# A change to a kernel

A Trainium2 kernel in raw Bass. Each change is traced through the code before it is run; then its result is given, and at the end why.

## The inputs

From the reference program:

~~~python
kernel_name = 'mk_conv_attn_hybrid_d4_conv_nhwc768_r4_2fae20'
~~~

The reference program's inputs, by name, type and shape:

~~~text
x: float32 [4, 16, 16, 192]
L0_conv_in_proj_w: float32 [192, 192]
L0_conv_conv_w: float32 [96, 1, 3, 3]
L0_conv_conv_b: float32 [96]
L0_conv_x_proj_w: float32 [4, 44, 96]
L0_conv_dt_projs_w: float32 [4, 96, 12]
L0_conv_dt_projs_b: float32 [4, 96]
L0_conv_A_logs: float32 [384, 16]
L0_conv_Ds: float32 [384]
L0_conv_out_norm_g: float32 [96]
L0_conv_out_norm_b: float32 [96]
L0_conv_out_proj_w: float32 [192, 96]
L1_conv_w_qkv: float32 [192, 576]
L1_conv_w_out: float32 [192, 192]
L2_attn_w_qkv: float32 [576, 192]
L2_attn_b_qkv: float32 [576]
L2_attn_w_proj: float32 [192, 192]
L2_attn_b_proj: float32 [192]
L2_attn_w_fc1: float32 [768, 192]
L2_attn_b_fc1: float32 [768]
L2_attn_w_fc2: float32 [192, 768]
L2_attn_b_fc2: float32 [192]
L2_attn_g1: float32 [192]
L2_attn_beta1: float32 [192]
L2_attn_g2: float32 [192]
L2_attn_beta2: float32 [192]
L2_attn_scales: float32 [13]
L2_ffn_gate_w: float32 [16, 192]
L2_ffn_w1: float32 [16, 512, 192]
L2_ffn_w2: float32 [16, 192, 512]
L2_ffn_w3: float32 [16, 512, 192]
L2_ffn_sw1: float32 [1024, 192]
L2_ffn_sw2: float32 [192, 1024]
L2_ffn_sw3: float32 [1024, 192]
L3_attn_w_qkv: float32 [192, 576]
L3_attn_b_qkv: float32 [576]
L3_attn_w_out: float32 [192, 192]
L3_attn_b_out: float32 [192]
L3_ffn_Wr: float32 [8, 192]
L3_ffn_Wi: float32 [8, 768, 192]
L3_ffn_bi: float32 [8, 768]
L3_ffn_Wo: float32 [8, 192, 768]
L3_ffn_bo: float32 [8, 192]
~~~

## The kernel

This version passes the check below. Parts that the changes do not touch are left out, as marked.

~~~python
import concourse.bass as bass
from concourse import mybir
from contextlib import ExitStack
import math
F32 = mybir.dt.float32
BF16 = mybir.dt.bfloat16
F16 = mybir.dt.float16
I16 = mybir.dt.int16
I32 = mybir.dt.int32
U32 = mybir.dt.uint32
ALU = mybir.AluOpType
ACT = mybir.ActivationFunctionType
# ... lines 13 to 17 left out
T = NB * L
C = 192
P = 128
CH = C // 2
NT = T // P
# ... lines 23 to 28 left out
    def sb(self, name, shape, dt=F32):
        return self.stack.enter_context(self.nc.sbuf_tensor(name, shape, dt))
    def ps(self, name, shape, dt=F32):
# ... lines 32 to 60 left out
    def __init__(self, ctx, pre, buffers=None):
        s = lambda n: ctx.sem(f"{pre}_{n}")
        self.stats, self.gmean, self.spread, self.gvar = s("gn_stats"), s("gn_gmean"), s("gn_spread"), s("gn_gvar")
        self.var, self.std, self.scale, self.out = s("gn_var"), s("gn_std"), s("gn_scale"), s("gn_out")
        sb = lambda n, sh: (buffers or ctx).sb(f"{pre}_{n}", sh)
# ... lines 66 to 72 left out
    def vector(self, v, src, dst, ps, ready, order=range(2 * NB)):
# ... lines 74 to 98 left out
    def tensor(self, pe, group, ps, ready=None):
# ... lines 100 to 144 left out
NG = DI // CG
KD = 4
# ... lines 147 to 155 left out
def scan_layer(nc, const, X, D):
    with ExitStack() as stack:
        ctx = Ctx(nc, stack)
# ... lines 159 to 177 left out
        ps = ctx.ps("ps_l1", [P, 8, BANK])
        d_dram = nc.dram_tensor("scan_d", (KD, DI, T), F32, kind="Internal").ap()
        S = lambda n: ctx.sem(f"l1_{n}")
# ... lines 181 to 191 left out
        stored = [S(f"stored{k}") for k in range(KD)]
# ... lines 193 to 197 left out
        turned, stats, var, std, rstd, normed, back, gate, res_ps, res = (
            S("turned"), S("stats"), S("var"), S("std"), S("rstd"), S("normed"), S("back"), S("gate"), S("res_ps"), S("res"))
        STEPS = 2 * NG
# ... lines 201 to 215 left out
        before = inner.sb("before_f", [P, P])
# ... lines 217 to 225 left out
        with nc.Block() as block:
            @block.sync
            def _(sp_):
                for h in range(2):
                    sp_.dma_start(xT[:, h, :], D["xT"][:, h, :]).then_inc(loaded_xT[h], 16)
                sp_.dma_start(group[:, :], D["group"]).then_inc(loaded_g, 16)
                for dst, src in ((w_in, "w_in"), (cw, "cw"), (cb, "cb"), (const["ident"], "ident"), (Dk, "Dk"), (gamma, "out_g"),
                                 (beta, "out_b")):
                    sp_.dma_start(dst[:], D[src]).then_inc(loaded_w, 16)
                for dst, src in ((wdt, "wdt"), (dtw, "dtw"), (dtb, "dtb"), (Alog, "Alog")):
                    sp_.dma_start(dst[:], D[src]).then_inc(loaded_p, 16)
                sp_.dma_start(qw["sc"][:], D["q_scales"].partition_broadcast(P)).then_inc(q_loaded, 16)
                for dst, src in ((wB, "wB"), (wC, "wC"), (before, "before"), (sel, "sel"), (selT, "selT"), (w_out, "w_out0")):
# ... lines 239 to 249 stand in the diff
                pool.memset(pad[:], 0.0).then_inc(cleared, 1)
                pool.memset(const["all"][:, :], 1.0).then_inc(constants, 1)
# ... lines 252 to 254 left out
            def _(v):
# ... lines 256 to 259 left out
                v.tensor_copy(const["identb"][:, :], const["ident"][:, :]).then_inc(constants, 1)
                v.tensor_copy(const["identh"][:, :], const["ident"][:, :]).then_inc(constants, 1)
# ... lines 262 to 278 left out
                v.tensor_copy(const["before"][:, :], before[:, :]).then_inc(constants, 1)
            @block.scalar
            def _(act):
                gn.scalar(act)
                act.wait_ge(loaded_w, 112)
                for n in range(PTAPS):
                    at = TAPS - PTAPS + n
                    act.activation(diag[:, n, :], const["ident"][0:DI, 0:DI], ACT.Copy, scale=cw[:, at:at + 1]).then_inc(diagonal, 1)
# ... lines 287 to 358 left out
        with nc.Block() as block:
            @block.sync
            def _(sync):
                def store(i):
                    sync.wait_ge(d_ready, i + 1)
                    sync.dma_start(d_dram[ORDER[i]], dd[:, i, :]).then_inc(stored[i], 16)
# ... lines 365 to 468 left out
            def _(act):
# ... lines 470 to 494 left out
                def integer(w, i):
# ... lines 496 to 503 left out
                    act.activation(qw[q_weights[w][1]][:, :] if i == 3 else src, src, ACT.Identity if i in (0, 3) else ACT.Relu,
                                   scale=qw["rc"][0:parts, unit:unit + 1] if i == 0 else (1.0 if i == 1 else -1.0),
# ... lines 506 to 613 left out
HE = 16
# ... lines 615 to 618 left out
PAIR = 6 * HE
NG3 = NH // HG
VPAD = 3 * 32
def neighbour_layer(nc, K, X, D):
    with ExitStack() as stack:
        ctx = Ctx(nc, stack)
# ... lines 625 to 648 left out
        ps = ctx.ps("ps_l2", [P, 8, BANK])
        S = lambda n: ctx.sem(f"l2_{n}")
# ... lines 651 to 656 left out
        o_sb, bc, inverse, normed, o_proj, added = S("o_sb"), S("bc"), S("inverse"), S("normed"), S("o_proj"), S("added")
        v_hi, p_act, p_vec, p_low = S("v_hi"), S("p_act"), S("p_vec"), S("p_low")
        lift = ctx.sb("n_lift", [P, 1])
        QS = HE ** -0.5
        ORDER = (0, 2, 1, 3)
        UNITS = 3 * NH // 2
        HEADS = NB * NH
# ... lines 664 to 667 left out
        with nc.Block() as block:
# ... lines 669 to 770 left out
            def _(act):
# ... lines 772 to 775 left out
                def take_high(i):
                    half, o = i // 4, ORDER[i % 4]
                    act.wait_ge(proj, i + 1)
                    act.activation(hi[:, o, half * BANK:(half + 1) * BANK], ps[0:CH, i if i < 4 else 2 + i % 2, :], ACT.Copy,
                                   scale=QS if o < 2 else 1.0).then_inc(high, 1)
# ... lines 781 to 983 left out
def quantised_layer(nc, K, X, D):
    with ExitStack() as stack:
        ctx = Ctx(nc, stack)
        sc, rc, wqk, wv, wp, w1, w2 = (K["q"][n] for n in ("sc", "rc", "wqk", "wv", "wp", "w1", "w2"))
        U = ctx.sb("q_U", [P, NT, C])
# ... lines 989 to 1031 left out
        ps = ctx.ps("ps_l3", [P, 8, BANK])
        S = lambda n: ctx.sem(f"l3_{n}")
# ... lines 1034 to 1038 left out
        taken, late_part, minus, unit = S("taken"), S("late_part"), S("minus"), S("unit")
# ... lines 1040 to 1042 left out
        prob, turned, turned_sb, summed, o_sb = S("prob"), S("turned"), S("turned_sb"), S("summed"), S("o_sb")
# ... lines 1044 to 1049 left out
        HEADS = NB * NH
        GROUP = NH // 2
        LAG = 10
        STEPS = HEADS + LAG + 2
# ... lines 1054 to 1056 left out
        TURN = LAG + NH + 3
# ... lines 1058 to 1061 left out
        with nc.Block() as block:
# ... lines 1063 to 1068 left out
            def _(pool):
# ... lines 1070 to 1111 left out
                for h in range(HEADS):
# ... lines 1113 to 1129 left out
                    if h >= TURN + 4 and h < TURN + 4 + 2 * NH and (h - TURN - 4) % NH < 3:
                        b, part = divmod(h - TURN - 4, NH)
# ... lines 1132 to 1380 left out
            def _(act):
# ... lines 1382 to 1400 left out
                def shift(h):
# ... lines 1402 to 1404 left out
                    act.activation(lt[:, h % 2, :, :].rearrange("p q k -> p (q k)"), ps[:, h % 2, :], ACT.Identity,
                                   scale=kf[:, K_ATTN:K_ATTN + 1], bias=kf[:, K_CENTRE:K_CENTRE + 1]).then_inc(shifted, 1)
# ... lines 1407 to 1655 left out
class Turned:
    def __init__(self, ctx):
        self.turned, self.copied = ctx.sem("uT_turned"), ctx.sem("uT_copied")
    def tensor(self, pe, use, ln, ln_use, U, ps, ident):
        for n in range(4):
            for t in range(4):
                ln.done(pe, ln_use, (n // 2) * 4 + t)
                mm = pe.transpose(ps[0:CH, n, t * P:(t + 1) * P], U[:, (n // 2) * 4 + t, (n % 2) * CH:(n % 2 + 1) * CH],
                                  ident[:, :])
            mm.then_inc(self.turned, 1)
    def scalar(self, act, use, uT, ps):
        for n in range(4):
            act.wait_ge(self.turned, 4 * use + n + 1)
# ... lines 1669 to 1671 left out
CA = P
CB = C - CA
XS = 16.0
WS = 256.0
BS = 2 * P
XW = 3 * P
# ... lines 1678 to 1683 stand in the diff
def expert_layer(nc, K, X, D, ln, pre, use, routed, tiles, gated, R, out=None):
    WU = 2 if gated else 1
    NU = WU * tiles * P
    ND = tiles * C
    PAIRS = tiles // 2
    BANKS = 4 // WU
    NR = NT * routed
    UNIT = 1 / (XS * WS)
    plan = []
    sets = 0
    if gated:
        plan += [Block("shared", q, 0) for q in range(4)]
        sets = 1
    FIRST = len(plan)
    ROUTED = routed + OVER
    plan += [Block("routed", n, sets + n) for n in range(ROUTED)]
    sets += ROUTED
    if gated:
        plan += [Block("shared", q, sets) for q in range(4)]
        sets += 1
    STEPS = len(plan)
# ... lines 1705 to 1709 left out
    begins = [min(b for b in range(STEPS) if plan[b].wset == w) for w in range(sets)]
    ends = [max(b for b in range(STEPS) if plan[b].wset == w) for w in range(sets)]
    NST = 4
    DIRECT = 2 if gated else 3
    EARLY = (FIRST + DIRECT) * PAIRS
# ... lines 1715 to 1721 stand in the diff
        ga = ctx.sb(f"{pre}_ga", [CA, 2, routed], F16)
        gb = ctx.sb(f"{pre}_gb", [2 * CB, 2, routed], F16)
        iota = ctx.sb(f"{pre}_iota", [P, routed])
        first = ctx.sb(f"{pre}_first", [P, routed])
        slots1 = ctx.sb(f"{pre}_slots1", [P, BS], F16)
        seat = ctx.sb(f"{pre}_seat", [P, NT, routed])
        hot = ctx.sb(f"{pre}_hot", [P, 2, NT, BS], F16)
# ... lines 1729 to 1731 left out
        besti = ctx.sb(f"{pre}_besti", [P, NT, 8], U32)
# ... lines 1733 to 1744 left out
        slot = ctx.sb(f"{pre}_slot", [P, 2 * NT], U32)
# ... lines 1746 to 1748 left out
        st_a = [ctx.sb(f"{pre}_sta{a}", [CA, NU]) for a in range(NST)]
        st_b = [ctx.sb(f"{pre}_stb{a}", [2 * CB, NU]) for a in range(NST)]
        st_d = [ctx.sb(f"{pre}_std{a}", [P, ND]) for a in range(NST)]
        wa_hi = [ctx.sb(f"{pre}_wa_hi{a}", [CA, NU], F16) for a in range(2)]
        wa_lo = [ctx.sb(f"{pre}_wa_lo{a}", [CA, NU], F16) for a in range(2)]
        wb_hi = [ctx.sb(f"{pre}_wb_hi{a}", [2 * CB, NU], F16) for a in range(2)]
        wb_lo = [ctx.sb(f"{pre}_wb_lo{a}", [2 * CB, NU], F16) for a in range(2)]
# ... lines 1756 to 1768 stand in the diff
        ps = ctx.ps(f"ps_{pre}", [P, 8, BANK])
        half_bank = lambda n: ps[:, n, 0:PARTS_X * P].bitcast(F16)
        S = lambda n: ctx.sem(f"{pre}_{n}")
# ... lines 1772 to 1779 stand in the diff
        scattered = [S(f"scattered{a}") for a in range(2)]
        comb_turned, comb_sb, bias_ps, bias_added = S("comb_turned"), S("comb_sb"), S("bias_ps"), S("bias_added")
        hi_ab, hi_d, lo_ab, lo_d = S("hi_ab"), S("hi_d"), S("lo_ab"), S("lo_d")
        early_high = S("early_high")
        turned, turned_sb, up, activated, h_full, h_high, h_done, down, taken, added = (
            S("turned"), S("turned_sb"), S("up"), S("activated"), S("h_full"), S("h_high"), S("h_done"), S("down"),
            S("taken"), S("added"))
        gathered = [S(f"gathered{t}") for t in range(NT)]
# ... lines 1788 to 1792 left out
        shared_before = lambda b: sum(p.kind == "shared" for p in plan[:b])
        routed_before = lambda b: sum(p.kind == "routed" for p in plan[:b])
        with nc.Block() as block:
            @block.sync
            def _(sync):
                def load(w):
                    a = w % NST
                    if w >= NST:
                        sync.wait_ge(lo_ab, 2 * (w - NST + 1))
                        sync.wait_ge(lo_d, w - NST + 1)
                    expert, late = source(w)
                    if late is None:
                        rows = lambda n: slice(expert * n, (expert + 1) * n)
                    else:
                        if late == 0:
                            sync.wait_ge(placed, 2)
                        pick_up = sync.value_load(who[0:1, late:late + 1], min_val=0, max_val=routed - 1)
                        rows = lambda n: ds(pick_up * n, n)
                    sync.dma_start(st_a[a][:, :], D[f"{pre}_ua"][rows(CA), :]).then_inc(w_in[a], 16)
                    for half in range(2):
                        sync.dma_start(st_b[a][half * CB:(half + 1) * CB, :], D[f"{pre}_ub"][rows(CB), :]).then_inc(w_in[a], 16)
                    sync.dma_start(st_d[a][:, :], D[f"{pre}_dn"][rows(P), :]).then_inc(w_in[a], 16)
                    if not gated:
                        if w >= 4:
                            sync.wait_ge(activated, tiles * (w - 3))
                        sync.dma_start(bias[:, w % 4, :], D[f"{pre}_b"][rows(P), :]).then_inc(b_in[w % 4], 16)
                def load_rows(n):
# ... lines 1820 to 1833 stand in the diff
                    sync.dma_start(bo[:, :], D[f"{pre}_bo"]).then_inc(loaded, 16)
# ... lines 1835 to 1840 stand in the diff
                    while ahead < sets and begins[ahead - NST] <= b - 1:
                        load(ahead)
# ... lines 1843 to 1853 stand in the diff
                        sync.dma_start(out[t * P:(t + 1) * P, :], X[:, t, :]).then_inc(out_done, 16)
                    sync.wait_ge(out_done, 16 * NT)
            @block.gpsimd
            def _(pool):
                def high(k):
                    b, q = divmod(k, PAIRS)
# ... lines 1860 to 1865 left out
                    src = h32[:, k % 3, :] if gated else act_out[:, k % 3, :]
                    pool.tensor_copy(h_hi[:, b % 2, q, :], src).then_inc(h_high, 1)
# ... lines 1868 to 1874 stand in the diff
                    if n >= 2:
# ... lines 1876 to 1903 stand in the diff
                ln.vector(v, use, X, U, 1e-5)
# ... lines 1905 to 1913 stand in the diff
                for q in (1, 3):
                    v.wait_ge(dense_turned, q + 1)
                    v.tensor_copy(xd[:, q, :, :].rearrange("p a t -> p (a t)"), half_bank(q)).then_inc(dense_sb, 1)
                def split_up(w):
                    a = w % 2
                    v.wait_ge(hi_ab, 2 * w + 1)
                    v.scalar_tensor_tensor(wa_lo[a][:, :], st_a[w % NST][:, :], WS, wa_hi[a][:, :], ALU.mult, ALU.subtract).then_inc(lo_ab, 1)
                    v.wait_ge(hi_ab, 2 * w + 2)
                    v.scalar_tensor_tensor(wb_lo[a][:, :], st_b[w % NST][:, :], WS, wb_hi[a][:, :], ALU.mult, ALU.subtract).then_inc(lo_ab, 1)
                def split_down(w):
                    a = w % 2
                    v.wait_ge(hi_d, w + 1)
                    v.scalar_tensor_tensor(wd_lo[a][:, :], st_d[w % NST][:, :], WS, wd_hi[a][:, :], ALU.mult, ALU.subtract).then_inc(lo_d, 1)
# ... lines 1927 to 1932 left out
                def low(k):
# ... lines 1934 to 1939 left out
                    v.tensor_tensor(h_lo[:, b % 2, q, :], src, h_hi[:, b % 2, q, :], ALU.subtract).then_inc(h_done, 1)
                def take_shared(b):
                    q = plan[b].arg
# ... lines 1943 to 1948 left out
                def combine(q):
                    v.wait_ge(added, shared_before(STEPS) - NT // 2 + 1 + q)
# ... lines 1951 to 1962 stand in the diff
                if gated:
                    step(v.tensor_reduce(mx[:, :], lp, AX.X, ALU.max))
                    step(v.tensor_tensor(lg[:], lp, spread(mx[:, :]), ALU.subtract))
# ... lines 1966 to 1997 left out
                def one_hot(n):
                    if n >= 2:
                        v.wait_ge(turned, n - 1)
# ... lines 2001 to 2053 left out
                if plan[STEPS - 1].kind == "shared":
                    take_shared(STEPS - 1)
                    v.wait_ge(added, shared_before(STEPS))
# ... lines 2057 to 2071 left out
            def _(act):
                def split_up(w):
                    a = w % 2
                    act.wait_ge(w_in[w % NST], 16 * WD * (w // NST + 1))
                    if w >= 2:
                        act.wait_ge(up, PAIRS * (ends[w - 2] + 1))
                    act.activation(wa_hi[a][:, :], st_a[w % NST][:, :], ACT.Copy, scale=WS).then_inc(hi_ab, 1)
                    act.activation(wb_hi[a][:, :], st_b[w % NST][:, :], ACT.Copy, scale=WS).then_inc(hi_ab, 1)
                def split_down(w):
# ... lines 2081 to 2084 left out
                    act.activation(wd_hi[a][:, :], st_d[w % NST][:, :], ACT.Copy, scale=WS).then_inc(hi_d, 1)
                ln.scalar(act, use)
                act.wait_ge(loaded, LOADS)
                act.activation(ga[:, 0, :], ga_f[:, :], ACT.Copy, scale=WS).then_inc(gate_hi, 1)
                act.activation(gb[:, 0, :], gb_f[:, :], ACT.Copy, scale=WS).then_inc(gate_hi, 1)
# ... lines 2090 to 2097 stand in the diff
                split_up(0)
                if gated:
                    act.wait_ge(route, 2)
                    act.activation(lg[:], lg[:], ACT.Exp, scale=UNIT).then_inc(route_act, 1)
# ... lines 2102 to 2104 left out
                def turn_rows(b):
                    n = plan[b].arg
                    act.wait_ge(turned, n + 1)
                    if b >= 2:
                        act.wait_ge(up, PAIRS * (b - 1))
                    if n < DIRECT:
                        act.activation(xt[n % 2][:, 0:2, :].rearrange("p a t -> p (a t)"), ps[:, 4, :], ACT.Copy)
                        act.activation(xt[n % 2][:, 2, :], ps[:, 5, 0:BS], ACT.Copy).then_inc(turned_sb, 1)
                        return
                    act.activation(xt[n % 2][:, :, :].rearrange("p a t -> p (a t)"), half_bank(4 + n % 2), ACT.Copy).then_inc(turned_sb, 1)
# ... lines 2115 to 2123 stand in the diff
                for b in range(STEPS):
                    w = plan[b].wset
                    if ends[w] == b and w + 1 < sets:
                        split_up(w + 1)
                    for q in range(PAIRS):
                        k = b * PAIRS + q
# ... lines 2130 to 2132 left out
                        if gated:
                            act.activation(act_out[:, k % 3, :], ps[:, 2 * (k % 2), :], ACT.Silu, scale=UNIT).then_inc(activated, 1)
                        else:
                            act.wait_ge(b_in[w % 4], 16 * (w // 4 + 1))
                            for i in range(2):
                                act.activation(act_out[:, k % 3, i * BS:(i + 1) * BS], ps[:, k % 4, i * BS:(i + 1) * BS], ACT.Gelu, scale=UNIT,
# ... lines 2139 to 2150 left out
                    if b + 1 < STEPS and plan[b + 1].kind == "routed":
                        turn_rows(b + 1)
                    if b >= 1 and plan[b - 1].kind == "routed":
                        take(b - 1)
                if plan[STEPS - 1].kind == "routed":
                    take(STEPS - 1)
            @block.tensor
            def _(pe):
                keep_busy(pe, K, ps[:, 7, :], 15)
                for q in range(4):
                    pe.wait_ge(row_lo, 2 * (q // 2 + 1))
                    pe.wait_ge(row_hi, 2 * (q // 2 + 1))
# ... lines 2163 to 2169 stand in the diff
                for t in range(NT):
                    out = ps[:, 6, t * routed:(t + 1) * routed]
                    rows = lambda part: xd[:, t // 2, part, (t % 2) * P:(t % 2 + 1) * P]
# ... lines 2173 to 2179 left out
                def turn(b):
                    n = plan[b].arg
                    if n < DIRECT:
                        pe.wait_ge(hot_ready, NT * (n + 1))
                        pe.wait_ge(turned_sb, n)
# ... lines 2185 to 2194 stand in the diff
                        pe.wait_ge(turned_sb, n - 1)
# ... lines 2196 to 2202 stand in the diff
                    a = w % 2
                    if begins[w] == b:
                        pe.wait_ge(lo_ab, 2 * w + 2)
                    if plan[b].kind == "routed":
                        pe.wait_ge(turned_sb, plan[b].arg + 1)
                        x = xt[plan[b].arg % 2]
                    else:
                        x = xd[:, plan[b].arg, :, :]
                    for q in range(PAIRS):
                        k = b * PAIRS + q
# ... lines 2213 to 2226 left out
                def down_block(b):
# ... lines 2228 to 2230 left out
                    pe.wait_ge(h_done, (b + 1) * PAIRS)
                    if b >= 2:
                        if plan[b - 2].kind == "routed":
                            pe.wait_ge(taken, plan[b - 2].arg + 1)
# ... lines 2235 to 2270 left out
                if not gated:
                    pe.wait_ge(picked, 2)
                    pe.wait_ge(activated, 2 * STEPS * PAIRS)
                    pe.wait_ge(turned_sb, ROUTED)
# ... lines 2275 to 2287 left out
GU = GT * P
GD = GT * C
# ... lines 2290 to 2296 stand in the diff
class LastWeights:
    def __init__(self, ctx):
# ... lines 2299 to 2315 left out
    def load(self, sync, D, w):
        if w >= 5:
            sync.wait_ge(self.lo_done, {5: 3, 6: 6, 7: 18}[w])
        a, b, d = self.raw(w)
        sync.dma_start(a, D["g_ua"][w * CA:(w + 1) * CA, :]).then_inc(self.w_in[w], 16)
        for half in range(2):
            sync.dma_start(b[half * CB:(half + 1) * CB, :], D["g_ub"][w * CB:(w + 1) * CB, :]).then_inc(self.w_in[w], 16)
        sync.dma_start(d, D["g_dn"][w * P:(w + 1) * P, :]).then_inc(self.w_in[w], 16)
# ... lines 2324 to 2327 left out
    def high(self, act, n):
# ... lines 2329 to 2333 left out
        act.activation(hi, src, ACT.Copy, scale=WS).then_inc(self.hi_done, 1)
# ... lines 2335 to 2338 left out
def last_layer(nc, K, X, D, ln, use, R, out):
# ... lines 2340 to 2342 left out
    with ExitStack() as stack:
        ctx = Ctx(nc, stack)
        front = ctx.sb("g_front", [P, 2 * NT * C])
        U = front[:, 0:NT * C].rearrange("p (t c) -> p t c", c=C)
        xd = front[:, NT * C:2 * NT * C].bitcast(F16).rearrange("p (q a t) -> p q a t", q=4, a=PARTS_X)
        got = front[:, :].rearrange("p (t j c) -> p t j c", t=NT, j=2)
        U16 = ctx.sb("g_U16", [P, 2, NT, GX], F16)
        row_of = ctx.sb("g_row_of", [P, G_DIRECT, 2], F16)
# ... lines 2351 to 2358 left out
        hot = ctx.sb("g_hot", [P, G_DIRECT, NT, P], F16)
# ... lines 2360 to 2374 left out
        slot = ctx.sb("g_slot", [P, 2 * NT], U32)
# ... lines 2376 to 2381 left out
        xg = [ctx.sb(f"g_xg{a}", [P, XW + 2], F16) for a in range(G_X)]
# ... lines 2383 to 2386 left out
        o_sb = ctx.sb("g_o", [P, G_O, C])
# ... lines 2388 to 2390 left out
        ps = ctx.ps("ps_g", [P, 8, BANK])
        half_bank = lambda n: ps[:, n, 0:PARTS_X * P].bitcast(F16)
        S = lambda n: ctx.sem(f"g_{n}")
        loaded, gate_hi, gate_sb = S("loaded"), S("gate_hi"), S("gate_sb")
        x_in = [S(f"x_in{a}") for a in range(G_X)]
        d_in = [S(f"d_in{a}") for a in range(3)]
        sent = [S(f"sent{a}") for a in range(G_O)]
        named, second, direct_rows = S("named"), S("second"), S("direct_rows")
        row_hi, row_lo, dense_turned, dense_sb = S("row_hi"), S("row_lo"), S("dense_turned"), S("dense_sb")
        logits, route, route_act, top = S("logits"), S("route"), S("route_act"), S("top")
        picked, ranked, placed = S("picked"), S("ranked"), S("placed")
        scattered = [S(f"scattered{a}") for a in range(2)]
        comb_turned, comb_sb, bias_ps, bias_added = S("comb_turned"), S("comb_sb"), S("bias_ps"), S("bias_added")
        hot_ready, up_copied, early_high = S("hot_ready"), S("up_copied"), S("early_high")
        turned, turned_sb, up, activated, h_high, h_done, down, taken = (
            S("turned"), S("turned_sb"), S("up"), S("activated"), S("h_high"), S("h_done"), S("down"), S("taken"))
        gathered = [S(f"gathered{t}") for t in range(NT)]
        combined, out_done = S("combined"), S("out_done")
        counts = ps[:, 6, NR:NR + GE]
        with nc.Block() as block:
            @block.sync
            def _(sync):
# ... lines 2413 to 2423 left out
                def load_down(d):
                    if d == 0:
                        sync.wait_ge(placed, 2)
                        sync.wait_ge(R.lo_done, 3 * GE)
# ... lines 2428 to 2434 left out
                for j in range(2):
                    sync.dma_start(U16[:, j, :, XW:GX], D["g_rows"][:, j, :, :]).then_inc(named, 16)
# ... lines 2437 to 2442 left out
                for a in range(G_O):
                    sync.wait_ge(sent[a], 16 * ((G_BLOCKS + G_O - 1 - a) // G_O))
                for t in range(NT):
                    sync.dma_start(got[:, t, :, :], K["scratch_o"][2 * t * P:2 * (t + 1) * P, :].rearrange("(p j) c -> p j c", j=2)
                                   ).then_inc(gathered[t], 16)
# ... lines 2448 to 2452 left out
            def _(pool):
                def scatter(n):
                    j, t = divmod(n, NT)
                    if n >= 2:
                        pool.wait_ge(scattered[n % 2], 16 * (n // 2))
                    pool.indirect_dma_start(out=K["scratch_g"][:, :],
                                            out_offset=bass.IndirectOffsetOnAxis(ap=slot[:, n:n + 1], axis=0),
                                            in_=U16[:, j, t, :], in_offset=None).then_inc(scattered[n % 2], 16)
                def send(b):
                    pool.wait_ge(taken, b + 1)
                    if b == 0:
                        pool.wait_ge(direct_rows, 16)
                    row = row_of[:, b, :] if b < G_DIRECT else xg[b % G_X][:, XW:XW + 2]
# ... lines 2466 to 2472 stand in the diff
                pool.wait_ge(second, 1)
                pool.wait_ge(named, 32)
                for n in range(2 * NT):
                    scatter(n)
                gone = 0
                for k in range(EARLY, 2 * G_BLOCKS):
# ... lines 2479 to 2483 left out
                    while g == 1 and gone < min(b, (3 * (b - G_DIRECT) + 4) // 2):
                        send(gone)
                        gone += 1
                send(G_BLOCKS - 1)
            @block.vector
            def _(v):
                step = Chain(v, route)
                ln.vector(v, use, X, U, 1e-5)
                for n in range(2):
                    at = slice(n * NT // 2, (n + 1) * NT // 2)
                    v.wait_ge(row_hi, 2 * n + 1)
                    v.scalar_tensor_tensor(U16[:, 0, at, CA:2 * CA], U[:, at, 0:CA], XS, U16[:, 0, at, 0:CA], ALU.mult, ALU.subtract).then_inc(row_lo, 1)
                    v.wait_ge(row_hi, 2 * n + 2)
                    v.scalar_tensor_tensor(U16[:, 0, at, C + CA:2 * C], U[:, at, CA:C], XS, U16[:, 0, at, 2 * CA:C + CA], ALU.mult, ALU.subtract).then_inc(row_lo, 1)
                v.wait_ge(gate_hi, 2)
                v.scalar_tensor_tensor(ga[:, 1, :], ga_f[:, :], WS, ga[:, 0, :], ALU.mult, ALU.subtract).then_inc(gate_sb, 1)
                v.scalar_tensor_tensor(gb[:, 1, :], gb_f[:, :], WS, gb[:, 0, :], ALU.mult, ALU.subtract).then_inc(gate_sb, 1)
# ... lines 2501 to 2503 left out
                def low(k):
# ... lines 2505 to 2509 left out
                    v.tensor_tensor(h_lo[:, b % 2, g, :], act_out[:, k % 3, :], h_hi[:, b % 2, g, :], ALU.subtract).then_inc(h_done, 1)
# ... lines 2511 to 2772 left out
def attention_layer(nc, K, X, D, ln, tr, use, R):
    with ExitStack() as stack:
        ctx = Ctx(nc, stack)
        U = ctx.sb("a_U", [P, NT, C])
# ... lines 2777 to 2791 left out
        ps = ctx.ps("ps_l5", [P, 8, BANK])
        S = lambda n: ctx.sem(f"l5_{n}")
        loaded, biased, proj, evac, vals, v_sb = S("loaded"), S("biased"), S("proj"), S("evac"), S("vals"), S("v_sb")
        scores, peak, expd, norm, normed, turned, turned_sb, out_ps, out_sb, res_ps, res = (
            S("scores"), S("peak"), S("expd"), S("norm"), S("normed"), S("turned"), S("turned_sb"), S("out_ps"), S("out_sb"),
            S("res_ps"), S("res"))
        with nc.Block() as block:
# ... lines 2799 to 2852 left out
            def _(act):
# ... lines 2854 to 2860 left out
                for o in range(4):
                    for half in range(NHALF):
                        n = 2 * o + half
                        act.wait_ge(proj, n + 1)
                        act.activation(qk[:, o, half * BANK:(half + 1) * BANK], ps[0:CH, n % 4, :], ACT.Identity,
                                       scale=C ** -0.5 if o < 2 else 1.0, bias=bqk[:, o:o + 1]).then_inc(evac, 1)
# ... lines 2867 to 2889 left out
            def _(pe):
# ... lines 2891 to 2911 left out
                for n in range(NB + 3):
# ... lines 2913 to 2921 left out
                    if 1 <= n <= NB:
# ... lines 2923 to 2930 left out
                        mm.then_inc(turned, 1)
# ... lines 2932 to 2953 left out
def program(nc, D, out):
    with ExitStack() as stack:
        ctx = Ctx(nc, stack)
# ... lines 2957 to 2964 stand in the diff
                   "wqk": ctx.sb("q_wqk", [CH, 2 * 6 * P], BF16), "wv": ctx.sb("q_wv", [CH, 2 * C], BF16),
                   "wp": ctx.sb("q_wp", [CH, 2 * C]), "w1": ctx.sb("q_w1", [CH, 2 * FF], BF16),
                   "w2": ctx.sb("q_w2", [P, FT * C], BF16), "quantised": ctx.sem("q_quantised")},
             "scratch_clear": ctx.sem("scratch_clear"), "zero": ctx.sb("zero", [P, XW], F16)}
# ... lines 2969 to 2975 left out
        R = LastWeights(ctx)
        if LAYERS > 3:
            expert_layer(nc, K, X, D, ln, "m", 0, 16, 4, True, R)
# ... lines 2979 to 2985 left out
def _layouts(i):
# ... lines 2987 to 3015 left out
    row = np.arange(PAIR)
    head, part, e = row // (3 * HE), row // HE % 3, row % HE
    picks = []
    for at in range(3):
# ... lines 3020 to 3022 left out
    for at in range(3):
# ... lines 3024 to 3028 left out
    slot = np.arange(P)
# ... lines 3030 to 3074 left out
    o["iota"] = con(np.tile(np.arange(16, dtype=np.float32), (P, 1)))
    ch = np.arange(CH)
    p = np.arange(P)
    f = lambda a: con(a.astype(np.float32))
    o["group"] = f((ch[:, None] // 6 == ch[None, :] // 6) / np.float32(6))
    o["selT"] = f((ch[:, None, None] == CG * np.arange(NG)[None, :, None] + p[None, None, :] % CG).transpose(2, 1, 0))
    o["sel"] = f(ch[:, None, None] == CG * np.arange(NG)[None, :, None] + p[None, None, :] % CG)
    o["ident"] = f(np.eye(P))
    o["before"] = f(p[:, None] < p[None, :])
    o["slots1"] = con(np.tile(np.arange(1, BS + 1, dtype=np.float16), (P, 1)))
    o["g_first"] = con(np.tile(P * np.arange(GE, dtype=np.float32), (P, 1)))
# ... lines 3086 to 3092 stand in the diff
    near = (np.arange(HW)[None, :] >= start[:, None]) & (np.arange(HW)[None, :] < start[:, None] + HK)
    i, j = np.divmod(np.arange(T) % L, HW)
    one = np.arange(HW)
# ... lines 3096 to 3098 left out
def kernel(**inputs):
# ... lines 3100 to 3104 left out
    D = {n: nc.dram_tensor(f"in_{n}", a.shape, mybir.dt.from_np(a.dtype), kind="ExternalInput").ap()
# ... lines 3106 to 3110 left out
~~~

## The check

Each version is built for the chip and then run in the instruction-level simulator with its race detector on. The run must end, and the outputs must be finite and agree with the reference within bounds. A version can fail by a data race, a semaphore race, a deadlock, NaN or inf, wrong values, a read of memory that it has not written, or a refusal by the build. The simulator fills memory that was never written with NaN and refuses most reads of bytes that still belong to an earlier tile.

## Change 1, to the kernel above

~~~diff
--- before.py
+++ after.py
@@ -239,11 +239,12 @@
                     sp_.dma_start(dst[:], D[src]).then_inc(loaded_s, 16)
                 sp_.dma_start(X[:, :, :], D["x"].rearrange("(t p) c -> p t c", p=P)).then_inc(loaded_s, 16)
                 sp_.wait_ge(zeroed, 1)
-                sp_.dma_start(const["scratch_x"].rearrange("(p n) c -> p n c", p=P),
+                sp_.dma_start(const["scratch_x"][:, 0:XW].rearrange("(p n) c -> p n c", p=P),
                               const["zero"][:, :].unsqueeze(1).broadcast_to([P, SLOTS // P, XW])).then_inc(const["scratch_clear"], 16)
                 sp_.dma_start(const["scratch_g"][:, 0:XW].rearrange("(p n) c -> p n c", p=P),
                               const["zero"][:, :].unsqueeze(1).broadcast_to([P, G_BLOCKS, XW])).then_inc(const["scratch_clear"], 16)
-                sp_.dma_start(const["scratch_g"][:, XW:XW + 4], D["g_spare"]).then_inc(const["scratch_clear"], 16)
+                sp_.dma_start(const["scratch_g"][:, XW:XW + 4], D["g_spare"][0:G_BLOCKS * P, :]).then_inc(const["scratch_clear"], 16)
+                sp_.dma_start(const["scratch_x"][:, XW:XW + 4], D["g_spare"]).then_inc(const["scratch_clear"], 16)
             @block.gpsimd
             def _(pool):
                 pool.memset(const["zero"][:, :], 0.0).then_inc(zeroed, 1)
@@ -1678,6 +1679,9 @@
 PARTS_X = 3
 OVER = (2 * T - 2) // BS
 SLOTS = (16 + OVER) * BS
+M_X = 5
+M_O = 4
+GX = XW + 32
 class Block:
     def __init__(self, kind, arg, wset):
         self.kind, self.arg, self.wset = kind, arg, wset
@@ -1715,7 +1719,8 @@
     with ExitStack() as stack:
         ctx = Ctx(nc, stack)
         U = ctx.sb(f"{pre}_U", [P, NT, C])
-        U16 = ctx.sb(f"{pre}_U16", [P, NT, XW], F16)
+        U16 = ctx.sb(f"{pre}_U16", [P, 2, NT, GX], F16)
+        row_of = ctx.sb(f"{pre}_row_of", [P, 2, DIRECT, 2], F16)
         xd = ctx.sb(f"{pre}_xd", [P, 4, PARTS_X, BS], F16)
         ga_f = ctx.sb(f"{pre}_ga_f", [CA, routed])
         gb_f = ctx.sb(f"{pre}_gb_f", [2 * CB, routed])
@@ -1756,13 +1761,13 @@
         wd_hi = [ctx.sb(f"{pre}_wd_hi{a}", [P, ND], F16) for a in range(2)]
         wd_lo = [ctx.sb(f"{pre}_wd_lo{a}", [P, ND], F16) for a in range(2)]
         bias = ctx.sb(f"{pre}_bias", [P, 4, tiles])
-        xg = [ctx.sb(f"{pre}_xg{a}", [P, 2, XW], F16) for a in range(3)]
+        xg = [ctx.sb(f"{pre}_xg{a}", [P, 2, XW + 2], F16) for a in range(M_X)]
         xt = [ctx.sb(f"{pre}_xt{a}", [P, PARTS_X, BS], F16) for a in range(2)]
         act_out = ctx.sb(f"{pre}_act", [P, 3, BANK])
         h32 = ctx.sb(f"{pre}_h32", [P, 3, BANK])
         h_hi = ctx.sb(f"{pre}_h_hi", [P, 2, PAIRS, BANK], F16)
         h_lo = ctx.sb(f"{pre}_h_lo", [P, 2, PAIRS, BANK], F16)
-        o_sb = ctx.sb(f"{pre}_o", [P, 2, 2, C])
+        o_sb = ctx.sb(f"{pre}_o", [P, M_O, 2, C])
         got = ctx.sb(f"{pre}_got", [P, NT, 2, C])
         bo = ctx.sb(f"{pre}_bo", [routed, C])
         combT = ctx.sb(f"{pre}_combT", [routed, T])
@@ -1772,8 +1777,9 @@
         loaded, gate_hi, gate_sb = S("loaded"), S("gate_hi"), S("gate_sb")
         w_in = [S(f"w_in{a}") for a in range(NST)]
         b_in = [S(f"b_in{a}") for a in range(4)]
-        x_in = [S(f"x_in{a}") for a in range(3)]
-        stored = [S(f"stored{a}") for a in range(2)]
+        x_in = [S(f"x_in{a}") for a in range(M_X)]
+        sent = [S(f"sent{a}") for a in range(M_O)]
+        named, second, direct_rows = S("named"), S("second"), S("direct_rows")
         row_hi, row_lo, dense_turned, dense_sb = S("row_hi"), S("row_lo"), S("dense_turned"), S("dense_sb")
         logits, route, route_act, top = S("logits"), S("route"), S("route_act"), S("top")
         picked, ranked, placed = S("picked"), S("ranked"), S("placed")
@@ -1820,14 +1826,15 @@
                     if n == DIRECT:
                         for a in range(2):
                             sync.wait_ge(scattered[a], 16 * NT)
-                    if n >= DIRECT + 3:
-                        sync.wait_ge(turned, n - 2)
-                    sync.dma_start(xg[n % 3][:, :, :], K["scratch_x"][n * BS:(n + 1) * BS, :].rearrange("(i p) c -> p i c", p=P)
-                                   ).then_inc(x_in[n % 3], 16)
-                def store(n):
-                    sync.wait_ge(taken, n + 1)
-                    sync.dma_start(K["scratch_y"][n * BS:(n + 1) * BS, :].rearrange("(i p) c -> p i c", p=P),
-                                   o_sb[:, n % 2, :, :]).then_inc(stored[n % 2], 16)
+                    if n >= DIRECT + M_X:
+                        sync.wait_ge(turned, n - M_X + 1)
+                        sync.wait_ge(sent[(n - M_X) % M_O], 32 * ((n - M_X) // M_O + 1))
+                    sync.dma_start(xg[n % M_X][:, :, :], K["scratch_x"][n * BS:(n + 1) * BS, 0:XW + 2].rearrange("(i p) c -> p i c", p=P)
+                                   ).then_inc(x_in[n % M_X], 16)
+                    if n == DIRECT:
+                        for i in range(2):
+                            sync.dma_start(row_of[:, i, :, :], K["scratch_x"][0:DIRECT * BS, XW:XW + 2].rearrange(
+                                "(d i p) c -> i p d c", i=2, p=P)[i]).then_inc(direct_rows, 16)
                 for dst, src in ((ga_f, f"{pre}_ga"), (gb_f, f"{pre}_gb"), (iota, "iota"), (first, "first")):
                     sync.dma_start(dst[:], D[src][:, 0:dst.shape[1]]).then_inc(loaded, 16)
                 if not gated:
@@ -1835,6 +1842,8 @@
                 sync.dma_start(slots1[:, :], D["slots1"]).then_inc(loaded, 16)
                 for w in range(NST):
                     load(w)
+                for j in range(2):
+                    sync.dma_start(U16[:, j, :, XW:GX], D["g_rows"][:, j, :, :]).then_inc(named, 16)
                 clear_last(sync, K)
                 ahead = NST
                 for b in range(-2, STEPS + 2):
@@ -1843,11 +1852,14 @@
                         ahead += 1
                     if 0 <= b + 2 < STEPS and plan[b + 2].kind == "routed" and plan[b + 2].arg >= DIRECT:
                         load_rows(plan[b + 2].arg)
-                    if 0 <= b - 2 < STEPS and plan[b - 2].kind == "routed":
-                        store(plan[b - 2].arg)
-                        if plan[b - 2].arg == ROUTED - 1:
-                            for n in range(2):
-                                R.load(sync, D, n)
+                    if 0 <= b - 2 < STEPS and plan[b - 2].kind == "routed" and plan[b - 2].arg == ROUTED - 1:
+                        for a in range(M_O):
+                            sync.wait_ge(sent[a], 32 * ((ROUTED + M_O - 1 - a) // M_O))
+                        for t in range(NT):
+                            sync.dma_start(got[:, t, :, :], K["scratch_y"][2 * t * P:2 * (t + 1) * P, :].rearrange("(p j) c -> p j c", j=2)
+                                           ).then_inc(gathered[t], 16)
+                        for n in range(2):
+                            R.load(sync, D, n)
                 if out is not None:
                     for t in range(NT):
                         sync.wait_ge(combined, min(2 * t + 3, 2 * NT))
@@ -1868,7 +1880,7 @@
                 def scatter(n):
                     j, t = divmod(n, NT)
                     if n == 0:
-                        pool.wait_ge(K["scratch_clear"], 48)
+                        pool.wait_ge(K["scratch_clear"], 64)
                         pool.wait_ge(row_lo, 4)
                         pool.wait_ge(row_hi, 4)
                         pool.wait_ge(placed, 1)
@@ -1876,28 +1888,25 @@
                         pool.wait_ge(scattered[n % 2], 16 * (n // 2))
                     pool.indirect_dma_start(out=K["scratch_x"][:, :],
                                             out_offset=bass.IndirectOffsetOnAxis(ap=slot[:, n:n + 1], axis=0),
-                                            in_=U16[:, t, :], in_offset=None).then_inc(scattered[n % 2], 16)
-                def gather(t, j):
-                    if t == 0 and j == 0:
-                        for n in range(2):
-                            pool.wait_ge(stored[n], 16 * ((ROUTED + 1 - n) // 2))
-                    pool.indirect_dma_start(out=got[:, t, j, :], out_offset=None, in_=K["scratch_y"][:, :],
-                                            in_offset=bass.IndirectOffsetOnAxis(ap=slot[:, j * NT + t:j * NT + t + 1], axis=0)
-                                            ).then_inc(gathered[t], 16)
-                BACK = {STEPS * PAIRS - 5: 1, STEPS * PAIRS - 4: 3, STEPS * PAIRS - 3: 5, STEPS * PAIRS - 2: 8, STEPS * PAIRS - 1: 11}
-                moved = 0
-                back = 0
+                                            in_=U16[:, j, t, :], in_offset=None).then_inc(scattered[n % 2], 16)
+                def send(n):
+                    pool.wait_ge(taken, n + 1)
+                    if n == 0:
+                        pool.wait_ge(direct_rows, 32)
+                    for i in range(2):
+                        row = row_of[:, i, n, :] if n < DIRECT else xg[n % M_X][:, i, XW:XW + 2]
+                        pool.indirect_dma_start(out=K["scratch_y"][:, :],
+                                                out_offset=bass.IndirectOffsetOnAxis(ap=row.bitcast(U32), axis=0),
+                                                in_=o_sb[:, n % M_O, i, :], in_offset=None).then_inc(sent[n % M_O], 16)
+                pool.wait_ge(second, 1)
+                pool.wait_ge(named, 32)
+                for n in range(2 * NT):
+                    scatter(n)
                 for k in range(EARLY, STEPS * PAIRS):
-                    while moved < 2 * NT:
-                        scatter(moved)
-                        moved += 1
-                    while back < BACK.get(k, 0):
-                        gather(back // 2, back % 2)
-                        back += 1
                     high(k)
-                while back < 2 * NT:
-                    gather(back // 2, back % 2)
-                    back += 1
+                    if k % PAIRS == PAIRS - 1:
+                        for n in range(routed_before(k // PAIRS - 1), routed_before(k // PAIRS)):
+                            send(n)
             @block.vector
             def _(v):
                 step = Chain(v, route)
@@ -1905,9 +1914,9 @@
                 for n in range(2):
                     at = slice(n * NT // 2, (n + 1) * NT // 2)
                     v.wait_ge(row_hi, 2 * n + 1)
-                    v.scalar_tensor_tensor(U16[:, at, CA:2 * CA], U[:, at, 0:CA], XS, U16[:, at, 0:CA], ALU.mult, ALU.subtract).then_inc(row_lo, 1)
+                    v.scalar_tensor_tensor(U16[:, 0, at, CA:2 * CA], U[:, at, 0:CA], XS, U16[:, 0, at, 0:CA], ALU.mult, ALU.subtract).then_inc(row_lo, 1)
                     v.wait_ge(row_hi, 2 * n + 2)
-                    v.scalar_tensor_tensor(U16[:, at, C + CA:2 * C], U[:, at, CA:C], XS, U16[:, at, 2 * CA:C + CA], ALU.mult, ALU.subtract).then_inc(row_lo, 1)
+                    v.scalar_tensor_tensor(U16[:, 0, at, C + CA:2 * C], U[:, at, CA:C], XS, U16[:, 0, at, 2 * CA:C + CA], ALU.mult, ALU.subtract).then_inc(row_lo, 1)
                 v.wait_ge(gate_hi, 2)
                 v.scalar_tensor_tensor(ga[:, 1, :], ga_f[:, :], WS, ga[:, 0, :], ALU.mult, ALU.subtract).then_inc(gate_sb, 1)
                 v.scalar_tensor_tensor(gb[:, 1, :], gb_f[:, :], WS, gb[:, 0, :], ALU.mult, ALU.subtract).then_inc(gate_sb, 1)
@@ -1951,12 +1960,13 @@
                     for j in range(2):
                         for t in (2 * q, 2 * q + 1):
                             if j == 0:
-                                v.wait_ge(gathered[t], 32)
+                                v.wait_ge(gathered[t], 16)
                             else:
                                 v.wait_ge(combined, 4 * q + 1 + t % 2)
                             v.scalar_tensor_tensor(X[:, t, :], got[:, t, j, :], wts[:, t, j:j + 1], X[:, t, :], ALU.mult, ALU.add
                                                    ).then_inc(combined, 1)
                 split_up(0)
+                v.tensor_copy(U16[:, 1, :, 0:XW], U16[:, 0, :, 0:XW]).then_inc(second, 1)
                 v.wait_ge(logits, 1)
                 lp = ps[:, 6, 0:NR].rearrange("p (t e) -> p t e", t=NT)
                 spread = lambda a: a.unsqueeze(2).broadcast_to([P, NT, routed])
@@ -2090,8 +2100,8 @@
                 for n in range(2):
                     at = slice(n * NT // 2, (n + 1) * NT // 2)
                     ln.done(act, use, (n + 1) * NT // 2 - 1)
-                    act.activation(U16[:, at, 0:CA], U[:, at, 0:CA], ACT.Copy, scale=XS).then_inc(row_hi, 1)
-                    act.activation(U16[:, at, 2 * CA:C + CA], U[:, at, CA:C], ACT.Copy, scale=XS).then_inc(row_hi, 1)
+                    act.activation(U16[:, 0, at, 0:CA], U[:, at, 0:CA], ACT.Copy, scale=XS).then_inc(row_hi, 1)
+                    act.activation(U16[:, 0, at, 2 * CA:C + CA], U[:, at, CA:C], ACT.Copy, scale=XS).then_inc(row_hi, 1)
                 for q in (0, 2):
                     act.wait_ge(dense_turned, q + 1)
                     act.activation(xd[:, q, :, :].rearrange("p a t -> p (a t)"), half_bank(q), ACT.Copy).then_inc(dense_sb, 1)
@@ -2115,9 +2125,9 @@
                 def take(b):
                     n = plan[b].arg
                     act.wait_ge(down, b + 1)
-                    if n >= 2:
-                        act.wait_ge(stored[n % 2], 16 * (n // 2))
-                    act.activation(o_sb[:, n % 2, :, :], ps[:, 6 + b % 2, :].rearrange("p (i c) -> p i c", i=2)[:, :, 0:C], ACT.Copy,
+                    if n >= M_O:
+                        act.wait_ge(sent[n % M_O], 32 * (n // M_O))
+                    act.activation(o_sb[:, n % M_O, :, :], ps[:, 6 + b % 2, :].rearrange("p (i c) -> p i c", i=2)[:, :, 0:C], ACT.Copy,
                                    scale=1 / WS).then_inc(taken, 1)
                 if plan[0].kind == "routed":
                     turn_rows(0)
@@ -2163,7 +2173,7 @@
                     for part in range(PARTS_X):
                         for i in range(2):
                             mm = pe.transpose(half_bank(q)[:, part * BS + i * P:part * BS + (i + 1) * P],
-                                              U16[:, 2 * q + i, part * P:(part + 1) * P], K["identh"][:, :])
+                                              U16[:, 0, 2 * q + i, part * P:(part + 1) * P], K["identh"][:, :])
                     mm.then_inc(dense_turned, 1)
                 pe.wait_ge(dense_sb, 4)
                 pe.wait_ge(gate_sb, 2)
@@ -2185,10 +2195,10 @@
                         for part in range(PARTS_X):
                             out = ps[:, 4 + part // 2, (part % 2) * BS:(part % 2 + 1) * BS]
                             for t in range(NT):
-                                mm = pe.matmul(out, U16[:, t, part * P:(part + 1) * P], hot[:, n % 2, t, :], start=(t == 0), stop=(t == NT - 1))
+                                mm = pe.matmul(out, U16[:, 0, t, part * P:(part + 1) * P], hot[:, n % 2, t, :], start=(t == 0), stop=(t == NT - 1))
                         mm.then_inc(turned, 1)
                         return
-                    pe.wait_ge(x_in[n % 3], 16 * ((n - DIRECT) // 3 + 1))
+                    pe.wait_ge(x_in[n % M_X], 16 * ((n - DIRECT) // M_X + 1))
                     if n == DIRECT:
                         pe.wait_ge(turned_sb, n)
                     elif n >= 2:
@@ -2196,7 +2206,7 @@
                     for part in range(PARTS_X):
                         for i in range(2):
                             mm = pe.transpose(half_bank(4 + n % 2)[:, part * BS + i * P:part * BS + (i + 1) * P],
-                                              xg[n % 3][:, i, part * P:(part + 1) * P], K["identh"][:, :])
+                                              xg[n % M_X][:, i, part * P:(part + 1) * P], K["identh"][:, :])
                     mm.then_inc(turned, 1)
                 def up_block(b):
                     w = plan[b].wset
@@ -2290,7 +2300,6 @@
 G_OVER = (2 * T - 2) // P
 G_BLOCKS = GE + G_OVER
 G_DIRECT = 6
-GX = XW + 32
 G_O = 7
 G_X = 8
 G_TRIO = 3 * P
@@ -2466,7 +2475,7 @@
                     pool.indirect_dma_start(out=K["scratch_o"][:, :],
                                             out_offset=bass.IndirectOffsetOnAxis(ap=row.bitcast(U32), axis=0),
                                             in_=o_sb[:, b % G_O, :], in_offset=None).then_inc(sent[b % G_O], 16)
-                pool.wait_ge(K["scratch_clear"], 48)
+                pool.wait_ge(K["scratch_clear"], 64)
                 pool.wait_ge(row_lo, 4)
                 pool.wait_ge(row_hi, 4)
                 pool.wait_ge(placed, 1)
@@ -2957,8 +2966,8 @@
         X = ctx.sb("X", [P, NT, C])
         K = {"ident": ctx.sb("ident", [P, P]), "identb": ctx.sb("identb", [P, P], BF16), "identh": ctx.sb("identh", [P, P], F16),
              "before": ctx.sb("before", [P, P], BF16), "all": ctx.sb("all", [P, P], BF16),
-             "scratch_x": nc.dram_tensor("scratch_x", (SLOTS, XW), F16, kind="Internal").ap(),
-             "scratch_y": nc.dram_tensor("scratch_y", (SLOTS, C), F32, kind="Internal").ap(),
+             "scratch_x": nc.dram_tensor("scratch_x", (SLOTS, GX), F16, kind="Internal").ap(),
+             "scratch_y": nc.dram_tensor("scratch_y", (2 * T + SLOTS, C), F32, kind="Internal").ap(),
              "scratch_g": nc.dram_tensor("scratch_g", (G_BLOCKS * P, GX), F16, kind="Internal").ap(),
              "scratch_o": nc.dram_tensor("scratch_o", (2 * T + G_BLOCKS * P, C), F32, kind="Internal").ap(),
              "q": {"sc": ctx.sb("q_sc", [P, 13]), "rc": ctx.sb("q_rc", [P, 13]), "steps": ctx.sb("q_steps", [P, 4]),
@@ -3086,7 +3095,7 @@
     row = 2 * (P * np.arange(NT, dtype=np.uint32)[None, :] + p.astype(np.uint32)[:, None])
     row = np.stack([row, row + 1], axis=1)[..., None]
     o["g_rows"] = con(np.concatenate([row, np.zeros((P, 2, NT, (GX - XW) // 2 - 1), np.uint32)], axis=3)).view(np.float16)
-    row = 2 * T + np.arange(G_BLOCKS * P, dtype=np.uint32)
+    row = 2 * T + np.arange(SLOTS, dtype=np.uint32)
     o["g_spare"] = con(np.stack([row, np.zeros_like(row)], axis=1)).view(np.float16)
     o["first"] = con(np.tile(BS * np.arange(16, dtype=np.float32), (P, 1)))
     start = np.clip(np.arange(HW) - HK // 2, 0, HW - HK)
~~~

### Trace

1. Hunks in order.
- Scan sync: the `scratch_x` zero fill is limited to `0:XW`, `g_spare` is sliced for `scratch_g`, and a fourth `scratch_clear` DMA fills `scratch_x[:, XW:XW+4]`.
- `M_X = 5`, `M_O = 4`; `GX` moves up.
- `U16` becomes `[P, 2, NT, GX]`; `row_of` is new; `xg` has 5 slots of width `XW+2`; `o_sb` has 4 slots.
- Semaphores: five `x_in`, four `sent`, `named`, `second`, `direct_rows`; `stored` goes.
- `load_rows`: new waits, wider rows, `row_of` loads; `store` goes.
- Sync loads `g_rows` into `U16[:, j, :, XW:GX]`; `got` comes from plain DMAs after the `sent` waits.
- Pool: `scratch_clear` 64, scatter from `U16[:, j, t, :]`, `send` replaces `gather`.
- Vector: `U16[:, 0]` indexing, `gathered` 16, a copy into `U16[:, 1]`.
- Act and PE: indexing, `take` waits on `sent`, `x_in` modulo 5.
- Last layer waits 64; DRAM shapes grow; `g_spare` has `SLOTS` rows.

2. Constants. `range(4)` shared blocks of two tiles and `scattered ... 16 * NT` give NT = 8, T = 1024. OVER = 2046 // 256 = 7, SLOTS = 5888. For the call `"m", 0, 16, 4, True`: PAIRS = 2, FIRST = 4, ROUTED = 23, STEPS = 31, DIRECT = 2, EARLY = 12. Routed block n is plan step n + 4; steps 27 to 30 are shared. G_OVER = 15, so `G_BLOCKS * P` fits inside 5888 rows for any GE up to 31, and the router width is 16 at most by `iota`.

3. `scratch_clear`: four DMAs give 64, and both waiters now ask for 64. Only the full total meets it. The `scratch_x` fills cover disjoint columns, `0:384` and `384:388`. Columns 388 to 415 stay unwritten in empty slots, but `load_rows` reads only `0:XW + 2` and `row_of` reads `XW:XW + 2`.

4. Space per partition. `U16` goes from 6144 to 13312 bytes, `xg` from 4608 to 7720, `o_sb` from 3072 to 6144. Growth is about 13.4 KiB. Several tiles and `LastWeights` are left out, so the total cannot be formed; this remains a build risk.

5. The copy into `U16[:, 1]`. Vector writes the low halves with `scalar_tensor_tensor(U16[:, 0, at, CA:2 * CA], ...).then_inc(row_lo, 1)` and the same for `C + CA:2 * C`. The new line `v.tensor_copy(U16[:, 1, :, 0:XW], U16[:, 0, :, 0:XW])` reads them on the same engine. Is that read ordered after those writes? The Trainium skill's "VectorE: DVE Perf Modes" states that the drain does not make a same-engine read-after-write safe, and that a semaphore or an intervening op removes the stale read. Ops do intervene, but a semaphore edge is the stronger closure. Before the copy stands `v.wait_ge(dense_turned, q + 1)` for q = 1, 3, so vector waits for `dense_turned >= 4`. PE increments that on the q = 3 transposes, issued after `pe.wait_ge(row_lo, 2 * (q // 2 + 1))` = 4 and `row_hi` = 4. The chain covers all four vector writes and all four scalar writes. PE only reads `U16[:, 0]` alongside the copy.

6. Scatter. Pool waits `second` 1 and `named` 32, then at n = 0 `row_lo`, `row_hi`, `placed`. `named` comes from two DMAs, waited at their total. The source row is 416 wide, as is `scratch_x`; columns `0:384` come from compute and `384:416` from `g_rows`, shape `(P, 2, NT, 32)` in f16. All bytes are written. The `named` DMAs follow `load(0..3)` in the sync stream, which carry no wait since w < NST.

7. `row_of`. At n = DIRECT sync first waits both `scattered` at 128, then reads 512 rows of `scratch_x`. The pattern `(d i p) c -> i p d c` at `[i]` is `[128, 2, 2]`, matching `row_of[:, i, :, :]`. `send(0)` waits `direct_rows` 32, the total of two DMAs. `row_of[:, i, n, :]` sits at byte 8i + 4n within the tile; `xg[:, i, 384:386]` at 768 or 1540. Both are multiples of 4, and the same bitcast form appears in `last_layer`. `load_rows(2)` is issued at b = 4, after loads of sets whose waits are unchanged.

8. Send schedule. After `high(k)` for odd k, with B = k // 2, pool sends `range(routed_before(B - 1), routed_before(B))`. B = 6: `range(1, 2)`, so the first send is n = 1? `routed_before(5)` counts `plan[:5]`, which holds steps 0 to 4 and one routed block, n = 0. `routed_before(6)` = 2. So the range is (1, 2) and `send(1)` is first. Earlier B would give `send(0)`: B = 5 gives `range(routed_before(4), routed_before(5))` = `range(0, 1)`. B = 5 means k = 11, but the loop is `for k in range(EARLY, STEPS * PAIRS)` with EARLY = (4 + 2) * 2 = 12. k = 11 is never visited. `send(0)` is never issued.

9. Check of step 8 at the far end. In general block B sends n = B − 5: B = 7 sends 2, B = 27 sends 22 (`routed_before(26)` = 22, `routed_before(27)` = 23), B = 28 to 30 send nothing. Sent blocks are 1 to 22; block 0 is missing. The printed diff covers the pool body from `send` to `@block.vector`, with no other call to `send`.

10. Consequence for `sent[0]`. `take` for n = 4 runs `act.wait_ge(sent[n % M_O], 32 * (n // M_O))`, that is `sent[0] >= 32`. Slot 0 is incremented only by `send(0)`, `send(4)`, `send(8)` and so on. With `send(0)` absent, the first increments would come from `send(4)`, which begins with `pool.wait_ge(taken, n + 1)` = 5. `taken` reaches 5 only through `take` of n = 4, which is blocked. Scalar waits on pool, pool waits on scalar. Sync also stalls: `load_rows(5)` passes (5 < 7), `load_rows(7)` needs `sent[2] >= 32`, which comes, and `load_rows(9)` needs `sent[0] >= 64`, which does not. The final wait `sent[0] >= 32 * 6` = 192 could never be met either, as only five sends remain.

11. Is a race met before the stall? The wait `direct_rows >= 32` stands under `if n == 0` in `send`, so it vanishes with `send(0)`. `send(1)` has 1 < DIRECT and reads `row_of[:, i, 1, :]` after `high(13)` and `taken >= 2`. Does any chain order the sync DMAs into `row_of` before this read? No other instruction waits on `direct_rows`. The `row_of` DMAs are issued after the `xg[2]` load, and the Trainium skill's "DMA: Bandwidth & Descriptors" says completion is not FIFO per issuing engine; `x_in[2]` tells nothing about them, and later `x_in` completions neither. `high(13)` belongs to step 6, routed n = 2, which follows `turn` of n = 2 and hence `x_in[2] >= 16`, so the `row_of` DMAs have been issued or are about to be. The read is therefore unordered against a DMA write on every schedule, and `send(1)` precedes the block at `take(4)`: it needs only `taken >= 2`.

12. Remaining places. `gathered[t]` now has one DMA and waits 16. `x_in` for n = 2, 7, 12 waits 16, 32, 48 on slot 2. `xg` reuse waits both `turned` and `sent`. Spare rows `2T + slot` are unique and within `2T + SLOTS`. The ungated call, if any, is left out.

13. Weighing. Both faults follow from the lost `send(0)`. The deadlock at `take(4)` is certain if the run gets that far. Earlier, `send(1)` reads `row_of` with no wait on `direct_rows`, an unordered SBUF write and read that the race detector should meet first. A build refusal for space is possible but unproven. The forecast is a data race on `row_of` at `send(1)`, with the deadlock next in rank.

Verdict before the run: it fails with a data race (chance of passing: 3 in 100).

### Result

The version deadlocked.

~~~text
DeadlockException: Deadlock detected!
simulate(): machine quiescent with 8 timeline(s) still parked — deadlock:
  Core 0: ACT waits for PL, PL waits for ACT.
  Core 0: ACT is stuck at I-8966 (Activation, kernel.py:2130): m_sent0 (Sem126) is 0 and must be >= 32. PL I-7876 (DMACopy, kernel.py:1898) would add 16, but comes 1 instruction after I-7875, where PL is stuck; 9 more instructions would add to it.
  Core 0: PL is stuck at I-7875 (RegisterMove, just before kernel.py:1898): m_taken (Sem197) is 4 and must be >= 5. ACT I-8966 (Activation, kernel.py:2130) would add 1, but ACT is stuck at it; 18 more instructions would add to it.
  Core 0: SP is stuck at I-7442 (DMACopy, kernel.py:1817): m_lo_d (Sem207) is 7 and must be >= 8. DVE I-8424 (TensorScalarPtr, kernel.py:1935) would add 1, but comes 4 instructions after I-8417, where DVE is stuck; 17 more instructions would add to it.
  Core 0: DVE is stuck at I-8417 (TensorScalarPtr, kernel.py:1929): m_hi_ab (Sem102) is 16 and must be >= 17. ACT I-8969 (Activation, kernel.py:2088) would add 1, but comes 2 instructions after I-8966, where ACT is stuck; 33 more instructions would add to it.
  Core 0: PE is stuck at I-10279 (EventSemaphore, just before kernel.py:2231): m_lo_ab (Sem208) is 16 and must be >= 18. DVE I-8417 (TensorScalarPtr, kernel.py:1929) would add 1, but DVE is stuck at it; 33 more instructions would add to it.
~~~

## Trying a fix

Steps 8 and 10 found this: `m_sent0` is 0 and must be >= 32 because `send(0)` is never issued, while PL holds `m_taken` 4 below 5. A running counter must supply it. The ungated form would also lose `send(1)` and the last block, so a closing loop covers that.

~~~diff
--- before.py
+++ after.py
@@ -1903,9 +1903,14 @@
                 for n in range(2 * NT):
                     scatter(n)
+                gone = 0
                 for k in range(EARLY, STEPS * PAIRS):
                     high(k)
                     if k % PAIRS == PAIRS - 1:
-                        for n in range(routed_before(k // PAIRS - 1), routed_before(k // PAIRS)):
-                            send(n)
+                        while gone < routed_before(k // PAIRS):
+                            send(gone)
+                            gone += 1
+                while gone < ROUTED:
+                    send(gone)
+                    gone += 1
             @block.vector
             def _(v):
~~~

After `high(13)` the pool issues `send(0)` and `send(1)`, then one block per step to `send(22)`. `send(0)` restores the `direct_rows` wait before any read of `row_of`, and six sends bring `sent[0]` to 192. `take(4)` comes later than those sends, so no cycle is seen. The first run already showed that the build and its space hold. What remains is a fault later in the run, in the `got` loads, the left-out `clear_last` or the last layer. Chance of passing: 88 in 100.

The patched version passed the check.

The run confirms that the running counter clears the deadlock; the patched version was not run on a chip. The patch cures the fault and gives up nothing of the change. The forecast's "`take(4)` comes later than those sends" is false of the six: it needs `send(0)` alone, and `send(4)` to `send(20)` follow it. The closing loop issues nothing in the printed gated call with 16 experts; whether the program also makes an ungated call is not printed, so the run is not shown to exercise that loop.

## Why change 1 failed

The rule that decides the case is that a reuse wait which counts a fixed amount per block, here 32 from two DMAs, needs an issue of every earlier block of that slot. It comes from `act.wait_ge(sent[n % M_O], 32 * (n // M_O))`, which is met only if each earlier block of the slot was sent. Before the change the sync loop ran from b = -2 to STEPS + 1 and called `store` for each routed step, block 0 included.

A chip would hang too, since no schedule can meet either wait; the Trainium skill's "Debugging Trainium Hangs" names unsatisfiable semaphore waits as a cause of hangs.

The trace in hindsight. Steps 8 to 10 found the cause; step 13 ranked it second. It called the `row_of` read in `send(1)` an access "that the race detector should meet first", assuming without support that the checker would report it. PL is parked in `send(4)`, so `send(1)` was issued and the run ended in the deadlock; the message does not say why no race was reported. The cycle of step 10 followed from printed counts alone.

The `direct_rows` wait is indeed lost with `send(0)`, but step 11 overstates the result when it says that later `x_in` completions tell nothing and that the read is unordered on every schedule. `taken` reaches 2 only after ACT's `turn_rows` for n = 3 has waited for `turned` at 4, which follows `x_in[3]` at 16, and that load is issued on the sync queue after the `row_of` loads. By the page that step 11 cites, a 128-partition load uses all 16 DMA engines, and each engine's increment lands only after that engine's earlier writes. On that reading `row_of` has landed before `send(1)`; no run isolates this point. The patched version has the explicit wait, because `send(0)` waits `direct_rows` at 32 before `send(1)`.

Step 10's "Sync also stalls" names the wrong place: SP stops in `load` on `m_lo_d`, at w = 11 (`w - NST + 1` = 8), which b = 11 issues just before `load_rows(9)`. The growth of step 4's three tiles is 13352 bytes, about 13.0 KiB.

To carry over. When a send or store is scheduled from inside a loop that starts past zero, list the indices actually issued on the first and last trips and compare the total with every slot-reuse wait on its semaphore. A wait cycle proven by such counts ranks above a suspected race on indirect-DMA offsets where a chain of waits, as through `x_in[3]` here, orders the two accesses.
